# A change to a kernel

A Trainium2 kernel in Tile for eight cores. Each change is traced through the code before it is run; then its result is given, and at the end why.

## The inputs

From the reference program:

~~~python
kernel_name = 'mk_flamingo_gated_d1_seqx_r4_268c7f'
~~~

The reference program's inputs, by name, type and shape, before any split over the cores:

~~~text
x: bfloat16 [32, 128, 512]
ctx_2048: bfloat16 [32, 128, 512]
g_xattn: bfloat16 [1]
g_ffn: bfloat16 [1]
L0_xattn_q_w: bfloat16 [512, 512]
L0_xattn_q_b: bfloat16 [512]
L0_xattn_k_w: bfloat16 [512, 512]
L0_xattn_k_b: bfloat16 [512]
L0_xattn_v_w: bfloat16 [512, 512]
L0_xattn_v_b: bfloat16 [512]
L0_xattn_k_img_w: bfloat16 [512, 512]
L0_xattn_k_img_b: bfloat16 [512]
L0_xattn_v_img_w: bfloat16 [512, 512]
L0_xattn_v_img_b: bfloat16 [512]
L0_xattn_o_w: bfloat16 [512, 512]
L0_xattn_o_b: bfloat16 [512]
L0_xattn_norm_q_w: bfloat16 [512]
L0_xattn_norm_k_w: bfloat16 [512]
L0_xattn_norm_k_img_w: bfloat16 [512]
L0_ffn_gate_w: bfloat16 [512, 8]
L0_ffn_up_w: bfloat16 [512, 2048]
L0_ffn_down_w: bfloat16 [2048, 512]
L0_ffn_expert_weight: bfloat16 [512, 512]
L0_ffn_ln_gamma: bfloat16 [512]
L0_ffn_ln_beta: bfloat16 [512]
~~~

## The kernel

This version passes the check below.

~~~python
import concourse.bass as bass
import concourse.tile as tile
from concourse import mybir
from concourse.libnrt import (
    PhysicalAddress,
    get_dma_mask_from_physical,
    logical_to_physical_core_id,
)
from concourse.masks import make_identity
BF = mybir.dt.bfloat16
F32 = mybir.dt.float32
ACT = mybir.ActivationFunctionType
ALU = mybir.AluOpType
AX = mybir.AxisListType
ENG = mybir.EngineType
P = 128
D = 512
NB = 4
KC = 4
INTER = 2048
NI = INTER // P
def input_shard_spec():
    c8 = ("core_a", "core_b", "hbm")
    return {"x": (c8, None, None), "ctx_2048": (c8, None, None)}
def kernel(tc: tile.TileContext, ins: dict, outs: list) -> None:
    nc = tc.nc
    out = outs[0]
    pe, act, dve, pool, sp = nc.tensor, nc.scalar, nc.vector, nc.gpsimd, nc.sync
    with tc.tile_pool(name="const", bufs=1) as cst, tc.tile_pool(
        name="work", bufs=2
    ) as wk, tc.tile_pool(name="psum", bufs=1, space=bass.MemoryType.PSUM) as pp:
        def ps(name, tag):
            return pp.tile([P, 512], F32, tag=tag, name=name)
        def psb(name, tag):
            return pp.tile([P, 1024], BF, tag=tag, name=name)
        def ps2(name, tag):
            return pp.tile([P, 2, 512], F32, tag=tag, name=name)
        act.preload_act_table_set("natural_log_exp_and_others")
        ident = cst.tile([P, P], BF, name="ident")
        make_identity(nc, ident[:])
        ctx_s = wk.tile([P, NB, D], BF, name="ctx_s", tag="raw", bufs=4)
        x_s = cst.tile([P, NB, D], BF, name="x_s")
        wk_s = wk.tile([P, KC, D], BF, name="wk_s", tag="raw", bufs=4)
        wq_s = wk.tile([P, KC, D], BF, name="wq_s", tag="raw", bufs=4)
        wv_s = wk.tile([P, KC, D], BF, name="wv_s", tag="raw", bufs=4)
        wo_s = wk.tile([P, KC, D], BF, name="wo_s", tag="raw", bufs=4)
        we_s = cst.tile([P, KC, D], BF, name="we_s")
        up_s = cst.tile([P, KC, INTER], BF, name="up_s")
        dn_s = cst.tile([P, NI, D], BF, name="dn_s")
        gw_s = cst.tile([P, KC, 8], BF, name="gw_s")
        vec = cst.tile([20, P], BF, name="vec")
        bo_row = cst.tile([1, D], BF, name="bo_row")
        gam_b = cst.tile([P, D], BF, name="gam_b")
        bet_b = cst.tile([P, D], BF, name="bet_b")
        g_b = cst.tile([P, 2], BF, name="g_b")
        def wview(w):
            return w[:, :].rearrange("(k p) c -> p k c", p=P)
        def ldvec(q, i, n):
            q.dma_start(
                out=vec[4 * i : 4 * i + 4, :],
                in_=ins["L0_xattn_" + n][:].rearrange("(k p) -> k p", p=P),
            )
        xv = ins["x"][:, :, :].rearrange("b p c -> p b c")
        cxv = ins["ctx_2048"][:, :, :].rearrange("b p c -> p b c")
        wkv = wview(ins["L0_xattn_k_img_w"])
        sp.dma_start(out=ctx_s[:, 0:2], in_=cxv[:, 0:2])
        act.dma_start(out=wk_s[:, 0:2], in_=wkv[:, 0:2])
        sp.dma_start(out=ctx_s[:, 2:4], in_=cxv[:, 2:4])
        act.dma_start(out=wk_s[:, 2:4], in_=wkv[:, 2:4])
        ldvec(sp, 0, "q_b")
        ldvec(act, 1, "k_img_b")
        ldvec(sp, 2, "norm_q_w")
        ldvec(act, 3, "norm_k_img_w")
        ldvec(sp, 4, "v_img_b")
        sp.dma_start(out=x_s[:, 0:2], in_=xv[:, 0:2])
        sp.dma_start(out=x_s[:, 2:4], in_=xv[:, 2:4])
        sp.dma_start(out=wq_s[:], in_=wview(ins["L0_xattn_q_w"]))
        sp.dma_start(out=g_b[:, 0:1], in_=ins["g_xattn"][:].partition_broadcast(P))
        sp.dma_start(out=g_b[:, 1:2], in_=ins["g_ffn"][:].partition_broadcast(P))
        sp.dma_start(out=wv_s[:], in_=wview(ins["L0_xattn_v_img_w"]))
        sp.dma_start(out=bo_row[:], in_=ins["L0_xattn_o_b"][:].unsqueeze(0))
        sp.dma_start(out=wo_s[:], in_=wview(ins["L0_xattn_o_w"]))
        sp.dma_start(out=gam_b[:], in_=ins["L0_ffn_ln_gamma"][:].partition_broadcast(P))
        sp.dma_start(out=bet_b[:], in_=ins["L0_ffn_ln_beta"][:].partition_broadcast(P))
        upv = ins["L0_ffn_up_w"][:, :].rearrange("(k p) i -> p k i", p=P)
        for h in range(2):
            sp.dma_start(out=up_s[:, 2 * h : 2 * h + 2], in_=upv[:, 2 * h : 2 * h + 2])
        sp.dma_start(out=gw_s[:], in_=wview(ins["L0_ffn_gate_w"]))
        sp.dma_start(out=we_s[:], in_=wview(ins["L0_ffn_expert_weight"]))
        dnv = wview(ins["L0_ffn_down_w"])
        for h in range(2):
            sp.dma_start(out=dn_s[:, 8 * h : 8 * h + 8], in_=dnv[:, 8 * h : 8 * h + 8])
        onesms = cst.tile([P, P], BF, name="onesms")
        dve.memset(onesms[:], 1.0 / D)
        ones32 = cst.tile([P, 32], BF, name="ones32")
        dve.memset(ones32[:], 1.0)
        ones_row = cst.tile([1, P], BF, name="ones_row")
        dve.memset(ones_row[:], 1.0)
        eps5 = cst.tile([P, 1], F32, name="eps5")
        dve.memset(eps5[:], 1e-5)
        eps6 = cst.tile([P, 1], F32, name="eps6")
        dve.memset(eps6[:], 1e-6)
        selc = cst.tile([P, 4], F32, name="selc")
        dve.tensor_reduce(
            out=selc[:], in_=ident[:].rearrange("p (j t) -> p t j", t=32)[:, 0:4, :], axis=AX.X, op=ALU.add
        )
        sel = cst.tile([P, 4, P], BF, name="sel")
        for g in range(4):
            dve.tensor_copy(out=sel[:, g, :], in_=selc[:, g : g + 1].to_broadcast([P, P]))
        mneg = [cst.tile([P, 4, 32], BF, name=f"mneg{b}") for b in range(NB)]
        for b in range(NB):
            dve.memset(mneg[b][:], 0.0)
        tg = cst.tile([P, 2], F32, name="tg")
        tge = cst.tile([P, 2], F32, name="tge")
        cv = cst.tile([P, 20], F32, name="cv")
        bq, bk, nq, nk, bv = (cv[:, 4 * i : 4 * i + 4] for i in range(5))
        wprod = cst.tile([P, 4], F32, name="wprod")
        wbk = cst.tile([P, 4], F32, name="wbk")
        bvrep = cst.tile([P, KC, P], BF, name="bvrep")
        def evac(eng, o, i):
            if eng is act:
                act.copy(out=o, in_=i)
            else:
                eng.tensor_copy(out=o, in_=i)
        def TR(dst, src, k2, tag, eng):
            t = psb("tp", tag)
            for kk in range(2):
                for r in range(4):
                    k = 2 * k2 + kk
                    pe.transpose(
                        out=t[:, kk * 512 + r * P : kk * 512 + (r + 1) * P],
                        in_=src[:, r, k * P : (k + 1) * P],
                        identity=ident[:],
                    )
            evac(eng, dst[:, 2 * k2 : 2 * k2 + 2, :], t[:].rearrange("p (a b) -> p a b", a=2))
        def stats(src, mv):
            st = wk.tile([P, 6], F32, name="bnst", tag="bnst", bufs=4)
            dve.bn_stats(out=st[:], in_=src)
            dve.bn_aggr(out=mv, in_=st[:])
        def rsqrt(o, i, eps, tag):
            t = wk.tile(list(i.shape), F32, name="lnt", tag=tag, bufs=1)
            act.activation(out=t[:], in_=i, func=ACT.Ln, bias=eps)
            act.activation(out=o, in_=t[:], func=ACT.Exp, scale=-0.5)
        def wkt(name):
            return wk.tile([P, KC, D], BF, name=name, tag="T", bufs=4)
        ctxT, wkT, xnT, wqT = wkt("ctxT"), wkt("wkT"), wkt("xnT"), wkt("wqT")
        kT = cst.tile([P, 4, D], BF, name="kT")
        qT = cst.tile([P, 4, D], BF, name="qT")
        class Proj:
            def __init__(self, nm, wT, rhsT, bias, ev_scale, ev_bias, dstT, mstag):
                self.nm, self.wT, self.rhsT, self.bias = nm, wT, rhsT, bias
                self.ev_scale, self.ev_bias, self.dstT, self.mstag = ev_scale, ev_bias, dstT, mstag
                self.pre = wk.tile([P, 4, D], BF, name=nm + "pre", tag="qkpre", bufs=2)
                self.sq = {}
                self.bank = {}
            def mm(self, ob):
                if ob % 2 == 0:
                    self.bank[ob // 2] = ps2(self.nm + "p", ("s", "st")[ob // 2])
                pq = self.bank[ob // 2][:, ob % 2, :]
                for k in range(KC):
                    pe.matmul(
                        pq, self.wT[:, k, ob * P : (ob + 1) * P], self.rhsT[:, k, :],
                        start=(k == 0), stop=(k == KC - 1),
                    )
                sq = self.sq[ob] = wk.tile([P, D], BF, name=self.nm + "sq", tag="qksq", bufs=3)
                act.activation(out=sq[:], in_=pq, func=ACT.Square, bias=self.bias[:, ob : ob + 1])
                if self.ev_scale is None:
                    act.activation(
                        out=self.pre[:, ob, :], in_=pq, func=ACT.Identity, bias=self.ev_bias[:, ob : ob + 1]
                    )
                else:
                    act.activation(
                        out=self.pre[:, ob, :], in_=pq, func=ACT.Identity, bias=self.ev_bias[:, ob : ob + 1],
                        scale=self.ev_scale[:, ob : ob + 1],
                    )
            def ms(self, ob):
                if ob == 0:
                    self.pms = ps(self.nm + "ms", self.mstag)
                pe.matmul(self.pms[:], onesms[:], self.sq[ob][:], start=(ob == 0), stop=(ob == 3))
            def fin(self):
                self.r = wk.tile([P, D], BF, name=self.nm + "r", tag="qkr")
                rsqrt(self.r[:], self.pms[:], eps6[:], "lnqk")
            def mul(self, ob):
                dve.tensor_tensor(out=self.dstT[:, ob, :], in0=self.pre[:, ob, :], in1=self.r[:], op=ALU.mult)
        with tc.manual_schedule(engines={ENG.PE, ENG.DVE, ENG.Activation}):
            TR(ctxT, ctx_s, 0, "t", dve)
            TR(ctxT, ctx_s, 1, "po", act)
            TR(wkT, wk_s, 0, "ps", dve)
            TR(wkT, wk_s, 1, "m", act)
            pvec = psb("pvec", "t")
            pe.transpose(out=pvec[:, 0:20], in_=vec[:], identity=ident[0:20, 0:20])
            dve.tensor_copy(out=cv[:], in_=pvec[:, 0:20])
            dve.scalar_tensor_tensor(
                out=wprod[:], in0=nq, scalar=float(32 ** -0.5), in1=nk, op0=ALU.mult, op1=ALU.mult
            )
            dve.tensor_tensor(out=wbk[:], in0=wprod[:], in1=bk, op=ALU.mult)
            mv1 = cst.tile([P, NB, 2], F32, name="mv1")
            rs1 = cst.tile([P, NB], F32, name="rs1")
            xn = cst.tile([P, NB, D], BF, name="xn")
            K = Proj("k", wkT, ctxT, bk, wprod, wbk, kT, "po")
            Q = Proj("q", wqT, xnT, bq, None, bq, qT, "po")
            K.mm(0)
            for b in range(NB):
                stats(x_s[:, b, :], mv1[:, b, :])
            nm1 = cst.tile([P, NB], F32, name="nm1")
            dve.tensor_scalar(out=nm1[:], in0=mv1[:, :, 0], scalar1=-1.0, scalar2=None, op0=ALU.mult)
            K.mm(1)
            rsqrt(rs1[:], mv1[:, :, 1], eps5[:], "lns")
            for b in range(NB):
                pool.tensor_scalar(
                    out=xn[:, b, :], in0=x_s[:, b, :], scalar1=nm1[:, b : b + 1], scalar2=rs1[:, b : b + 1],
                    op0=ALU.add, op1=ALU.mult,
                )
            K.ms(0)
            K.mm(2)
            K.ms(1)
            TR(wqT, wq_s, 0, "ps", dve)
            K.mm(3)
            K.ms(2)
            TR(wqT, wq_s, 1, "m", dve)
            TR(xnT, xn, 0, "t", dve)
            K.ms(3)
            TR(xnT, xn, 1, "ps", dve)
            Q.mm(0)
            K.fin()
            for ob in range(4):
                K.mul(ob)
            Q.mm(1)
            Q.ms(0)
            Q.mm(2)
            Q.ms(1)
            wvT = wkt("wvT")
            TR(wvT, wv_s, 0, "t", dve)
            Q.mm(3)
            Q.ms(2)
            TR(wvT, wv_s, 1, "m", dve)
            Q.ms(3)
            V = cst.tile([P, NB, D], BF, name="V")
            def VP(b, tag, eng):
                pv = ps("pv", tag)
                for k in range(KC):
                    pe.matmul(
                        pv[:], ctxT[:, k, b * P : (b + 1) * P], wvT[:, k, :], start=(k == 0), stop=(k == KC - 1)
                    )
                evac(eng, V[:, b, :], pv[:])
            Q.fin()
            for ob in range(4):
                Q.mul(ob)
            VP(0, "ps", act)
            VP(1, "t", act)
            act.activation(out=tge[:], in_=g_b[:], func=ACT.Exp, scale=2.0)
            dve.tensor_scalar(out=tge[:], in0=tge[:], scalar1=1.0, scalar2=None, op0=ALU.add)
            dve.reciprocal(out=tge[:], in_=tge[:])
            dve.tensor_scalar(out=tg[:], in0=tge[:], scalar1=-2.0, scalar2=1.0, op0=ALU.mult, op1=ALU.add)
            for k in range(KC):
                pool.tensor_copy(out=bvrep[:, k, :], in_=bv[:, k : k + 1].to_broadcast([P, P]))
            woT = wkt("woT")
            brep = cst.tile([P, D], F32, name="brep")
            gam2 = cst.tile([P, D], BF, name="gam2")
            bet2 = cst.tile([P, D], BF, name="bet2")
            x1b = cst.tile([P, NB, D], F32, name="x1b")
            xn2T = cst.tile([P, KC, D], BF, name="xn2T")
            st_ = {}
            def S(u):
                b, jp = divmod(u, 2)
                bs = slice(b * P, (b + 1) * P)
                s = st_["s", u] = ps2("s", "s")
                for g in range(4):
                    for jj in range(2):
                        j = 2 * jp + jj
                        rows = slice(32 * j, 32 * j + 32)
                        pe.matmul(
                            s[:, jj, g * P : (g + 1) * P], qT[rows, g, bs], kT[rows, g, bs],
                            start=True, stop=True, tile_position=(32 * j, 0),
                        )
            def MX(u):
                b, jp = divmod(u, 2)
                dve.tensor_reduce(
                    out=mneg[b][:, 2 * jp : 2 * jp + 2, 0:4],
                    in_=st_["s", u][:].rearrange("p a (g k) -> p a g k", g=4),
                    axis=AX.X, op=ALU.max, negate=True,
                )
            def M(u):
                b, jp = divmod(u, 2)
                rows = slice(64 * jp, 64 * jp + 64)
                pm = psb("pm", "t")
                pe.transpose(
                    out=pm[:, 0:P], in_=mneg[b][:].rearrange("p j t -> p (j t)"), identity=ident[:]
                )
                mT = st_["mT", u] = wk.tile([P, P], BF, name="mT", tag="mT")
                act.copy(out=mT[rows, :], in_=pm[rows, 0:P])
            def ST(u):
                b, jp = divmod(u, 2)
                bs = slice(b * P, (b + 1) * P)
                if jp == 0:
                    st_["PT", b] = wk.tile([P, 4, D], BF, name="PT", tag="qkpre", bufs=2)
                st = ps2("st", "st")
                mT = st_["mT", u]
                for g in range(4):
                    for jj in range(2):
                        j = 2 * jp + jj
                        rows = slice(32 * j, 32 * j + 32)
                        pe.matmul(
                            st[:, jj, g * P : (g + 1) * P], kT[rows, g, bs], qT[rows, g, bs],
                            start=True, stop=False, tile_position=(32 * j, 0),
                        )
                    for jj in range(2):
                        j = 2 * jp + jj
                        rows = slice(32 * j, 32 * j + 32)
                        pe.matmul(
                            st[:, jj, g * P : (g + 1) * P], sel[rows, g, :], mT[rows, :],
                            start=False, stop=True, tile_position=(32 * j, 0),
                        )
                act.activation(out=st_["PT", b][:, 2 * jp : 2 * jp + 2, :], in_=st[:], func=ACT.Exp)
            def PV(u):
                b, jp = divmod(u, 2)
                if jp == 0:
                    st_["psm", b] = ps("psm", "ps")
                    st_["po", b] = ps("po", "po")
                psm, po, PT = st_["psm", b], st_["po", b], st_["PT", b]
                for jj in range(2):
                    j = 2 * jp + jj
                    rows = slice(32 * j, 32 * j + 32)
                    pe.matmul(psm[rows, :], ones32[:], PT[:, j, :], start=True, stop=True, tile_position=(0, 32 * j))
                for g in range(4):
                    for jj in range(2):
                        j = 2 * jp + jj
                        h = 4 * g + j
                        rows = slice(32 * j, 32 * j + 32)
                        pe.matmul(
                            po[rows, g * P : (g + 1) * P], V[:, b, h * 32 : h * 32 + 32],
                            PT[:, j, g * P : (g + 1) * P], start=True, stop=True, tile_position=(0, 32 * j),
                        )
            def N1(b):
                rsum = st_["rsum", b] = wk.tile([P, D], F32, name="rsum", tag="rsum")
                act.activation(out=rsum[:], in_=st_["psm", b][:], func=ACT.Ln)
                act.activation(out=rsum[:], in_=rsum[:], func=ACT.Exp, scale=-1.0)
                xb = st_["xb", b] = wk.tile([P, D], F32, name="xb", tag="xb")
                pool.tensor_tensor(out=xb[:], in0=x_s[:, b, :], in1=brep[:], op=ALU.add)
            def N2(b):
                aT = st_["aT", b] = wk.tile([P, D], BF, name="aT", tag="aT")
                dve.tensor_tensor(out=aT[:], in0=st_["po", b][:], in1=st_["rsum", b][:], op=ALU.mult)
            def O(b):
                pout = st_["pout", b] = ps("pout", "m")
                aT = st_["aT", b]
                for g in range(4):
                    pe.matmul(pout[:], aT[:, g * P : (g + 1) * P], woT[:, g, :], start=(g == 0), stop=(g == 3))
            def X1(b):
                x1 = st_["x1", b] = wk.tile([P, D], F32, name="x1", tag="x1")
                dve.scalar_tensor_tensor(
                    out=x1[:], in0=st_["pout", b][:], scalar=tg[:, 0:1], in1=st_["xb", b][:],
                    op0=ALU.mult, op1=ALU.add,
                )
                mv = wk.tile([P, 2], F32, name="mv2", tag="mv2")
                nm = wk.tile([P, 1], F32, name="nm2", tag="nm2")
                rs = wk.tile([P, 1], F32, name="rs2", tag="rs2")
                stats(x1[:], mv[:])
                dve.tensor_scalar(out=nm[:], in0=mv[:, 0:1], scalar1=-1.0, scalar2=None, op0=ALU.mult)
                rsqrt(rs[:], mv[:, 1:2], eps5[:], "lnx")
                xn2 = st_["xn2", b] = wk.tile([P, D], BF, name="xn2", tag="xn2")
                pool.tensor_scalar(
                    out=xn2[:], in0=x1[:], scalar1=nm[:], scalar2=rs[:], op0=ALU.add, op1=ALU.mult
                )
                pool.tensor_tensor(out=x1b[:, b, :], in0=x1[:], in1=bet2[:], op=ALU.add)
            def X2(b, eng, tag="t"):
                xn2 = st_["xn2", b]
                t = psb("tp2", tag)
                for k in range(KC):
                    pe.transpose(out=t[:, k * P : (k + 1) * P], in_=xn2[:, k * P : (k + 1) * P], identity=ident[:])
                evac(eng, xn2T[:, :, b * P : (b + 1) * P], t[:, 0:512].rearrange("p (k q) -> p k q", k=KC))
            fin = cst.tile([P, NB, D], BF, name="fin")
            recv = cst.tile([P, NB, 7, D], BF, name="recv")
            hT = cst.tile([P, NI, D], BF, name="hT")
            sc = cst.tile([P, NB], F32, name="sc")
            def UP(half, i0, n, tag):
                hs = slice(half * 256, half * 256 + 256)
                ph = pp.tile([P, n, 256], F32, tag=tag, name="ph")
                for ii in range(n):
                    i = i0 + ii
                    for k in range(KC):
                        pe.matmul(
                            ph[:, ii, :], up_s[:, k, i * P : (i + 1) * P], xn2T[:, k, hs],
                            start=(k == 0), stop=(k == KC - 1),
                        )
                rl = wk.tile([P, n, 256], BF, name="rl", tag="rl", bufs=2)
                act.activation(out=rl[:], in_=ph[:], func=ACT.Relu)
                dve.tensor_tensor(out=hT[:, i0 : i0 + n, hs], in0=rl[:], in1=rl[:], op=ALU.mult)
            def GE(b, tg1, tg2):
                bs = slice(b * P, (b + 1) * P)
                pg = ps("pg", tg1)
                for k in range(KC):
                    pe.matmul(pg[:, 0:8], xn2T[:, k, bs], gw_s[:, k, :], start=(k == 0), stop=(k == KC - 1))
                m8 = wk.tile([P, 8], F32, name="m8", tag="m8")
                dve.max(out=m8[:], in_=pg[:, 0:8])
                dve.tensor_tensor(out=sc[:, b : b + 1], in0=m8[:, 0:1], in1=m8[:, 1:2], op=ALU.add)
                py = ps("py", tg2)
                for k in range(KC):
                    pe.matmul(py[:], xn2T[:, k, bs], we_s[:, k, :], start=(k == 0), stop=(k == KC - 1))
                ysb = st_["ysb", b] = wk.tile([P, D], F32, name="ysb", tag="ysb")
                act.activation(out=ysb[:], in_=py[:], func=ACT.Copy, scale=sc[:, b : b + 1])
            def DN(b, tag):
                bs = slice(b * P, (b + 1) * P)
                pd = st_["pd", b] = ps("pd", tag)
                for i in range(NI):
                    pe.matmul(pd[:], hT[:, i, bs], dn_s[:, i, :], start=(i == 0), stop=(i == NI - 1))
            def FIN(b):
                y = wk.tile([P, D], F32, name="y", tag="y")
                dve.tensor_tensor(out=y[:], in0=st_["pd", b][:], in1=st_["ysb", b][:], op=ALU.add)
                mv = wk.tile([P, 2], F32, name="mv3", tag="mv3")
                rs = wk.tile([P, 1], F32, name="rs3", tag="rs3")
                stats(y[:], mv[:])
                rsqrt(rs[:], mv[:, 1:2], eps5[:], "lny")
                dve.scalar_tensor_tensor(
                    out=y[:], in0=y[:], scalar=mv[:, 0:1], in1=gam2[:], op0=ALU.subtract, op1=ALU.mult
                )
                dve.scalar_tensor_tensor(
                    out=fin[:, b, :], in0=y[:], scalar=rs[:], in1=x1b[:, b, :], op0=ALU.mult, op1=ALU.add
                )
            S(0)
            MX(0)
            TR(woT, wo_s, 0, "m", act)
            M(0)
            S(1)
            MX(1)
            TR(woT, wo_s, 1, "po", act)
            ST(0)
            pbias = ps("pbias", "m")
            for k in range(KC):
                pe.matmul(pbias[:], bvrep[:, k, :], woT[:, k, :], start=(k == 0), stop=False)
            pe.matmul(pbias[:], ones_row[:], bo_row[:], start=False, stop=True)
            act.activation(out=brep[:], in_=pbias[:], func=ACT.Copy, scale=tg[:, 0:1])
            pool.tensor_scalar(
                out=gam2[:], in0=gam_b[:], scalar1=tg[:, 1:2], scalar2=1.0, op0=ALU.mult, op1=ALU.mult
            )
            pool.tensor_scalar(
                out=bet2[:], in0=bet_b[:], scalar1=tg[:, 1:2], scalar2=1.0, op0=ALU.mult, op1=ALU.mult
            )
            M(1)
            S(2)
            MX(2)
            VP(2, "m", dve)
            ST(1)
            PV(0)
            M(2)
            S(3)
            MX(3)
            VP(3, "m", dve)
            PV(1)
            ST(2)
            N1(0)
            M(3)
            S(4)
            N2(0)
            MX(4)
            ST(3)
            PV(2)
            O(0)
            X1(0)
            M(4)
            S(5)
            MX(5)
            PV(3)
            ST(4)
            N1(1)
            X2(0, dve)
            M(5)
            S(6)
            N2(1)
            MX(6)
            ST(5)
            PV(4)
            O(1)
            X1(1)
            M(6)
            S(7)
            MX(7)
            PV(5)
            ST(6)
            N1(2)
            X2(1, dve)
            M(7)
            N2(2)
            UP(0, 0, 4, "s")
            ST(7)
            PV(6)
            O(2)
            X1(2)
            UP(0, 4, 2, "t")
            PV(7)
            N1(3)
            UP(0, 6, 4, "st")
            N2(3)
            X2(2, dve)
            O(3)
            X1(3)
            UP(0, 10, 4, "s")
            UP(0, 14, 2, "m")
            X2(3, dve)
            GE(0, "t", "po")
            DN(0, "ps")
            GE(1, "t", "m")
            FIN(0)
            DN(1, "po")
            UP(1, 0, 4, "s")
            FIN(1)
            UP(1, 4, 4, "st")
            UP(1, 8, 4, "s")
            UP(1, 12, 4, "st")
            GE(2, "t", "m")
            GE(3, "t", "ps")
            DN(2, "po")
            FIN(2)
            DN(3, "s")
            FIN(3)
        outv = out[:, :, :].rearrange("(r b) p c -> p b r c", r=8)
        with tc.collective(replica_groups=[list(range(8))], shared_outs=[recv[:]], sems=NB) as cc:
            for b in range(NB):
                for arm in tc.SwitchCoreId([ENG.Pool, ENG.SP], n=128):
                    base = arm.logical - arm.logical % 8
                    rank = arm.logical % 8
                    phys = [logical_to_physical_core_id(base + r) for r in range(8)]
                    tgt = PhysicalAddress.from_phys(phys[0])
                    if rank == 0:
                        if b == 0:
                            cc.wait_entry_barrier(synchronizes=[])
                        inc = sum(bin(get_dma_mask_from_physical(phys[r], phys[0])).count("1") for r in range(1, 8))
                        cc.wait_inc(cc.sems[b], inc, acquire=[recv[:, b]])
                        sp.dma_start(out=outv[:, b, 0, :], in_=fin[:, b, :])
                        sp.dma_start(out=outv[:, b, 1:8, :], in_=recv[:, b])
                    else:
                        mask = get_dma_mask_from_physical(phys[rank], phys[0])
                        cc.remote_dma(
                            recv[:, b, rank - 1, :], fin[:, b, :], remote_sem=cc.sems[b],
                            dma_engine_mask=mask, pid=tgt.pnc, routing_id=tgt.rid,
                        )
~~~

## The check

Each version is built for the chip and then run in the instruction-level simulator with its race detector on. The run must end, and the outputs must be finite and agree with the reference within bounds. A version can fail by a data race, a semaphore race, a deadlock, NaN or inf, wrong values, a read of memory that it has not written, or a refusal by the build. The simulator fills memory that was never written with NaN and refuses most reads of bytes that still belong to an earlier tile. Tile gives a tile its slot at its first write; tiles of one tag take their slots in the order in which the code first writes them, while other ready work may be reordered; a deadlock over slots is found when the kernel is built.

## Change 1, to the kernel above

~~~diff
--- before.py
+++ after.py
@@ -38,9 +38,9 @@
         act.preload_act_table_set("natural_log_exp_and_others")
         ident = cst.tile([P, P], BF, name="ident")
         make_identity(nc, ident[:])
-        ctx_s = wk.tile([P, NB, D], BF, name="ctx_s", tag="raw", bufs=4)
         x_s = cst.tile([P, NB, D], BF, name="x_s")
         wk_s = wk.tile([P, KC, D], BF, name="wk_s", tag="raw", bufs=4)
+        ctx_s = wk.tile([P, NB, D], BF, name="ctx_s", tag="raw", bufs=4)
         wq_s = wk.tile([P, KC, D], BF, name="wq_s", tag="raw", bufs=4)
         wv_s = wk.tile([P, KC, D], BF, name="wv_s", tag="raw", bufs=4)
         wo_s = wk.tile([P, KC, D], BF, name="wo_s", tag="raw", bufs=4)
@@ -65,21 +65,21 @@
         wkv = wview(ins["L0_xattn_k_img_w"])
         sp.dma_start(out=ctx_s[:, 0:2], in_=cxv[:, 0:2])
         act.dma_start(out=wk_s[:, 0:2], in_=wkv[:, 0:2])
-        sp.dma_start(out=ctx_s[:, 2:4], in_=cxv[:, 2:4])
-        act.dma_start(out=wk_s[:, 2:4], in_=wkv[:, 2:4])
+        sp.dma_start(out=wk_s[:, 2:4], in_=wkv[:, 2:4])
+        act.dma_start(out=x_s[:, 0:2], in_=xv[:, 0:2])
         ldvec(sp, 0, "q_b")
         ldvec(act, 1, "k_img_b")
         ldvec(sp, 2, "norm_q_w")
         ldvec(act, 3, "norm_k_img_w")
         ldvec(sp, 4, "v_img_b")
-        sp.dma_start(out=x_s[:, 0:2], in_=xv[:, 0:2])
+        sp.dma_start(out=wq_s[:], in_=wview(ins["L0_xattn_q_w"]))
+        sp.dma_start(out=wv_s[:], in_=wview(ins["L0_xattn_v_img_w"]))
+        sp.dma_start(out=ctx_s[:, 2:4], in_=cxv[:, 2:4])
         sp.dma_start(out=x_s[:, 2:4], in_=xv[:, 2:4])
-        sp.dma_start(out=wq_s[:], in_=wview(ins["L0_xattn_q_w"]))
+        sp.dma_start(out=wo_s[:], in_=wview(ins["L0_xattn_o_w"]))
         sp.dma_start(out=g_b[:, 0:1], in_=ins["g_xattn"][:].partition_broadcast(P))
         sp.dma_start(out=g_b[:, 1:2], in_=ins["g_ffn"][:].partition_broadcast(P))
-        sp.dma_start(out=wv_s[:], in_=wview(ins["L0_xattn_v_img_w"]))
         sp.dma_start(out=bo_row[:], in_=ins["L0_xattn_o_b"][:].unsqueeze(0))
-        sp.dma_start(out=wo_s[:], in_=wview(ins["L0_xattn_o_w"]))
         sp.dma_start(out=gam_b[:], in_=ins["L0_ffn_ln_gamma"][:].partition_broadcast(P))
         sp.dma_start(out=bet_b[:], in_=ins["L0_ffn_ln_beta"][:].partition_broadcast(P))
         upv = ins["L0_ffn_up_w"][:, :].rearrange("(k p) i -> p k i", p=P)
@@ -133,6 +133,16 @@
                         identity=ident[:],
                     )
             evac(eng, dst[:, 2 * k2 : 2 * k2 + 2, :], t[:].rearrange("p (a b) -> p a b", a=2))
+        def TRh(dst, src, h, tag, eng):
+            t = psb("tp", tag)
+            for k in range(KC):
+                for r in range(2):
+                    pe.transpose(
+                        out=t[:, k * 256 + r * P : k * 256 + (r + 1) * P],
+                        in_=src[:, 2 * h + r, k * P : (k + 1) * P],
+                        identity=ident[:],
+                    )
+            evac(eng, dst[:, :, h * 256 : h * 256 + 256], t[:].rearrange("p (a b) -> p a b", a=KC))
         def stats(src, mv):
             st = wk.tile([P, 6], F32, name="bnst", tag="bnst", bufs=4)
             dve.bn_stats(out=st[:], in_=src)
@@ -142,51 +152,55 @@
             act.activation(out=t[:], in_=i, func=ACT.Ln, bias=eps)
             act.activation(out=o, in_=t[:], func=ACT.Exp, scale=-0.5)
         def wkt(name):
-            return wk.tile([P, KC, D], BF, name=name, tag="T", bufs=4)
+            return wk.tile([P, KC, D], BF, name=name, tag="T", bufs=6)
         ctxT, wkT, xnT, wqT = wkt("ctxT"), wkt("wkT"), wkt("xnT"), wkt("wqT")
         kT = cst.tile([P, 4, D], BF, name="kT")
         qT = cst.tile([P, 4, D], BF, name="qT")
         class Proj:
-            def __init__(self, nm, wT, rhsT, bias, ev_scale, ev_bias, dstT, mstag):
+            def __init__(self, nm, h, wT, rhsT, bias, ev_scale, ev_bias, dstT):
                 self.nm, self.wT, self.rhsT, self.bias = nm, wT, rhsT, bias
-                self.ev_scale, self.ev_bias, self.dstT, self.mstag = ev_scale, ev_bias, dstT, mstag
-                self.pre = wk.tile([P, 4, D], BF, name=nm + "pre", tag="qkpre", bufs=2)
-                self.sq = {}
-                self.bank = {}
-            def mm(self, ob):
-                if ob % 2 == 0:
-                    self.bank[ob // 2] = ps2(self.nm + "p", ("s", "st")[ob // 2])
-                pq = self.bank[ob // 2][:, ob % 2, :]
-                for k in range(KC):
-                    pe.matmul(
-                        pq, self.wT[:, k, ob * P : (ob + 1) * P], self.rhsT[:, k, :],
-                        start=(k == 0), stop=(k == KC - 1),
-                    )
-                sq = self.sq[ob] = wk.tile([P, D], BF, name=self.nm + "sq", tag="qksq", bufs=3)
-                act.activation(out=sq[:], in_=pq, func=ACT.Square, bias=self.bias[:, ob : ob + 1])
-                if self.ev_scale is None:
-                    act.activation(
-                        out=self.pre[:, ob, :], in_=pq, func=ACT.Identity, bias=self.ev_bias[:, ob : ob + 1]
-                    )
-                else:
-                    act.activation(
-                        out=self.pre[:, ob, :], in_=pq, func=ACT.Identity, bias=self.ev_bias[:, ob : ob + 1],
-                        scale=self.ev_scale[:, ob : ob + 1],
-                    )
-            def ms(self, ob):
-                if ob == 0:
-                    self.pms = ps(self.nm + "ms", self.mstag)
-                pe.matmul(self.pms[:], onesms[:], self.sq[ob][:], start=(ob == 0), stop=(ob == 3))
-            def fin(self):
-                self.r = wk.tile([P, D], BF, name=self.nm + "r", tag="qkr")
-                rsqrt(self.r[:], self.pms[:], eps6[:], "lnqk")
-            def mul(self, ob):
-                dve.tensor_tensor(out=self.dstT[:, ob, :], in0=self.pre[:, ob, :], in1=self.r[:], op=ALU.mult)
+                self.ev_scale, self.ev_bias, self.dstT = ev_scale, ev_bias, dstT
+                self.hs = slice(h * 256, h * 256 + 256)
+                self.pre = wk.tile([P, 4, 256], BF, name=nm + "pre", tag="qkpre", bufs=3)
+                self.sq = wk.tile([P, 4, 256], BF, name=nm + "sq", tag="qksq", bufs=2)
+            def mm(self, c, tag):
+                pq = ps(self.nm + "p", tag)
+                for oo in range(2):
+                    ob = 2 * c + oo
+                    for k in range(KC):
+                        pe.matmul(
+                            pq[:, oo * 256 : oo * 256 + 256], self.wT[:, k, ob * P : (ob + 1) * P],
+                            self.rhsT[:, k, self.hs], start=(k == 0), stop=(k == KC - 1),
+                        )
+                for oo in range(2):
+                    ob = 2 * c + oo
+                    src = pq[:, oo * 256 : oo * 256 + 256]
+                    act.activation(out=self.sq[:, ob, :], in_=src, func=ACT.Square, bias=self.bias[:, ob : ob + 1])
+                    if self.ev_scale is None:
+                        dve.tensor_scalar(
+                            out=self.pre[:, ob, :], in0=src, scalar1=self.ev_bias[:, ob : ob + 1], scalar2=None,
+                            op0=ALU.add,
+                        )
+                    else:
+                        dve.tensor_scalar(
+                            out=self.pre[:, ob, :], in0=src, scalar1=self.ev_scale[:, ob : ob + 1],
+                            scalar2=self.ev_bias[:, ob : ob + 1], op0=ALU.mult, op1=ALU.add,
+                        )
+            def ms(self, tag):
+                pms = ps(self.nm + "ms", tag)
+                for ob in range(4):
+                    pe.matmul(pms[:, 0:256], onesms[:], self.sq[:, ob, :], start=(ob == 0), stop=(ob == 3))
+                self.r = wk.tile([P, 256], BF, name=self.nm + "r", tag="qkr")
+                rsqrt(self.r[:], pms[:, 0:256], eps6[:], "lnqk")
+            def mul(self):
+                dve.tensor_tensor(
+                    out=self.dstT[:, :, self.hs], in0=self.pre[:],
+                    in1=self.r[:].unsqueeze(1).to_broadcast([P, 4, 256]), op=ALU.mult,
+                )
         with tc.manual_schedule(engines={ENG.PE, ENG.DVE, ENG.Activation}):
-            TR(ctxT, ctx_s, 0, "t", dve)
-            TR(ctxT, ctx_s, 1, "po", act)
-            TR(wkT, wk_s, 0, "ps", dve)
-            TR(wkT, wk_s, 1, "m", act)
+            TRh(ctxT, ctx_s, 0, "t", dve)
+            TR(wkT, wk_s, 0, "m", dve)
+            TR(wkT, wk_s, 1, "po", act)
             pvec = psb("pvec", "t")
             pe.transpose(out=pvec[:, 0:20], in_=vec[:], identity=ident[0:20, 0:20])
             dve.tensor_copy(out=cv[:], in_=pvec[:, 0:20])
@@ -195,46 +209,38 @@
             )
             dve.tensor_tensor(out=wbk[:], in0=wprod[:], in1=bk, op=ALU.mult)
             mv1 = cst.tile([P, NB, 2], F32, name="mv1")
+            nm1 = cst.tile([P, NB], F32, name="nm1")
             rs1 = cst.tile([P, NB], F32, name="rs1")
             xn = cst.tile([P, NB, D], BF, name="xn")
-            K = Proj("k", wkT, ctxT, bk, wprod, wbk, kT, "po")
-            Q = Proj("q", wqT, xnT, bq, None, bq, qT, "po")
-            K.mm(0)
-            for b in range(NB):
-                stats(x_s[:, b, :], mv1[:, b, :])
-            nm1 = cst.tile([P, NB], F32, name="nm1")
-            dve.tensor_scalar(out=nm1[:], in0=mv1[:, :, 0], scalar1=-1.0, scalar2=None, op0=ALU.mult)
-            K.mm(1)
-            rsqrt(rs1[:], mv1[:, :, 1], eps5[:], "lns")
-            for b in range(NB):
-                pool.tensor_scalar(
-                    out=xn[:, b, :], in0=x_s[:, b, :], scalar1=nm1[:, b : b + 1], scalar2=rs1[:, b : b + 1],
-                    op0=ALU.add, op1=ALU.mult,
-                )
-            K.ms(0)
-            K.mm(2)
-            K.ms(1)
-            TR(wqT, wq_s, 0, "ps", dve)
-            K.mm(3)
-            K.ms(2)
-            TR(wqT, wq_s, 1, "m", dve)
-            TR(xnT, xn, 0, "t", dve)
-            K.ms(3)
-            TR(xnT, xn, 1, "ps", dve)
-            Q.mm(0)
-            K.fin()
-            for ob in range(4):
-                K.mul(ob)
-            Q.mm(1)
-            Q.ms(0)
-            Q.mm(2)
-            Q.ms(1)
+            def LN1(h):
+                hb = slice(2 * h, 2 * h + 2)
+                for b in (2 * h, 2 * h + 1):
+                    stats(x_s[:, b, :], mv1[:, b, :])
+                dve.tensor_scalar(
+                    out=nm1[:, hb], in0=mv1[:, hb, 0], scalar1=-1.0, scalar2=None, op0=ALU.mult
+                )
+                rsqrt(rs1[:, hb], mv1[:, hb, 1], eps5[:], "lns")
+                for b in (2 * h, 2 * h + 1):
+                    pool.tensor_scalar(
+                        out=xn[:, b, :], in0=x_s[:, b, :], scalar1=nm1[:, b : b + 1], scalar2=rs1[:, b : b + 1],
+                        op0=ALU.add, op1=ALU.mult,
+                    )
+            K0 = Proj("k", 0, wkT, ctxT, bk, wprod, wbk, kT)
+            Q0 = Proj("q", 0, wqT, xnT, bq, None, bq, qT)
+            LN1(0)
+            K0.mm(0, "s")
+            K0.mm(1, "st")
+            TR(wqT, wq_s, 0, "m", act)
+            TR(wqT, wq_s, 1, "po", dve)
+            K0.ms("ps")
+            TRh(xnT, xn, 0, "t", dve)
+            K0.mul()
             wvT = wkt("wvT")
-            TR(wvT, wv_s, 0, "t", dve)
-            Q.mm(3)
-            Q.ms(2)
-            TR(wvT, wv_s, 1, "m", dve)
-            Q.ms(3)
+            TR(wvT, wv_s, 0, "m", act)
+            Q0.mm(0, "s")
+            Q0.mm(1, "st")
+            TR(wvT, wv_s, 1, "po", dve)
+            Q0.ms("ps")
             V = cst.tile([P, NB, D], BF, name="V")
             def VP(b, tag, eng):
                 pv = ps("pv", tag)
@@ -243,17 +249,11 @@
                         pv[:], ctxT[:, k, b * P : (b + 1) * P], wvT[:, k, :], start=(k == 0), stop=(k == KC - 1)
                     )
                 evac(eng, V[:, b, :], pv[:])
-            Q.fin()
-            for ob in range(4):
-                Q.mul(ob)
-            VP(0, "ps", act)
-            VP(1, "t", act)
-            act.activation(out=tge[:], in_=g_b[:], func=ACT.Exp, scale=2.0)
-            dve.tensor_scalar(out=tge[:], in0=tge[:], scalar1=1.0, scalar2=None, op0=ALU.add)
-            dve.reciprocal(out=tge[:], in_=tge[:])
-            dve.tensor_scalar(out=tg[:], in0=tge[:], scalar1=-2.0, scalar2=1.0, op0=ALU.mult, op1=ALU.add)
-            for k in range(KC):
-                pool.tensor_copy(out=bvrep[:, k, :], in_=bv[:, k : k + 1].to_broadcast([P, P]))
+            VP(0, "m", act)
+            Q0.mul()
+            LN1(1)
+            K1 = Proj("k", 1, wkT, ctxT, bk, wprod, wbk, kT)
+            Q1 = Proj("q", 1, wqT, xnT, bq, None, bq, qT)
             woT = wkt("woT")
             brep = cst.tile([P, D], F32, name="brep")
             gam2 = cst.tile([P, D], BF, name="gam2")
@@ -293,7 +293,7 @@
                 b, jp = divmod(u, 2)
                 bs = slice(b * P, (b + 1) * P)
                 if jp == 0:
-                    st_["PT", b] = wk.tile([P, 4, D], BF, name="PT", tag="qkpre", bufs=2)
+                    st_["PT", b] = wk.tile([P, 4, D], BF, name="PT", tag="PT")
                 st = ps2("st", "st")
                 mT = st_["mT", u]
                 for g in range(4):
@@ -370,39 +370,47 @@
                 evac(eng, xn2T[:, :, b * P : (b + 1) * P], t[:, 0:512].rearrange("p (k q) -> p k q", k=KC))
             fin = cst.tile([P, NB, D], BF, name="fin")
             recv = cst.tile([P, NB, 7, D], BF, name="recv")
-            hT = cst.tile([P, NI, D], BF, name="hT")
             sc = cst.tile([P, NB], F32, name="sc")
-            def UP(half, i0, n, tag):
-                hs = slice(half * 256, half * 256 + 256)
-                ph = pp.tile([P, n, 256], F32, tag=tag, name="ph")
+            def UP(b, i0, n, tag):
+                bs = slice(b * P, (b + 1) * P)
+                ph = pp.tile([P, n, P], F32, tag=tag, name="ph")
+                if i0 == 0:
+                    st_["hT", b] = wkt("hT")
+                hT = st_["hT", b][:].rearrange("p k (j t) -> p (k j) t", t=P)
                 for ii in range(n):
                     i = i0 + ii
                     for k in range(KC):
                         pe.matmul(
-                            ph[:, ii, :], up_s[:, k, i * P : (i + 1) * P], xn2T[:, k, hs],
+                            ph[:, ii, :], up_s[:, k, i * P : (i + 1) * P], xn2T[:, k, bs],
                             start=(k == 0), stop=(k == KC - 1),
                         )
-                rl = wk.tile([P, n, 256], BF, name="rl", tag="rl", bufs=2)
+                rl = wk.tile([P, n, P], BF, name="rl", tag="rl", bufs=2)
                 act.activation(out=rl[:], in_=ph[:], func=ACT.Relu)
-                dve.tensor_tensor(out=hT[:, i0 : i0 + n, hs], in0=rl[:], in1=rl[:], op=ALU.mult)
-            def GE(b, tg1, tg2):
+                dve.tensor_tensor(out=hT[:, i0 : i0 + n, :], in0=rl[:], in1=rl[:], op=ALU.mult)
+            def GA(b, tag):
                 bs = slice(b * P, (b + 1) * P)
-                pg = ps("pg", tg1)
+                pg = ps("pg", tag)
                 for k in range(KC):
                     pe.matmul(pg[:, 0:8], xn2T[:, k, bs], gw_s[:, k, :], start=(k == 0), stop=(k == KC - 1))
                 m8 = wk.tile([P, 8], F32, name="m8", tag="m8")
                 dve.max(out=m8[:], in_=pg[:, 0:8])
                 dve.tensor_tensor(out=sc[:, b : b + 1], in0=m8[:, 0:1], in1=m8[:, 1:2], op=ALU.add)
-                py = ps("py", tg2)
+            def EX(b, tag):
+                bs = slice(b * P, (b + 1) * P)
+                py = ps("py", tag)
                 for k in range(KC):
                     pe.matmul(py[:], xn2T[:, k, bs], we_s[:, k, :], start=(k == 0), stop=(k == KC - 1))
-                ysb = st_["ysb", b] = wk.tile([P, D], F32, name="ysb", tag="ysb")
+                ysb = st_["ysb", b] = wk.tile([P, D], BF, name="ysb", tag="ysb", bufs=4)
                 act.activation(out=ysb[:], in_=py[:], func=ACT.Copy, scale=sc[:, b : b + 1])
-            def DN(b, tag):
+            def DN(b, tag, i0, n):
                 bs = slice(b * P, (b + 1) * P)
-                pd = st_["pd", b] = ps("pd", tag)
-                for i in range(NI):
-                    pe.matmul(pd[:], hT[:, i, bs], dn_s[:, i, :], start=(i == 0), stop=(i == NI - 1))
+                if i0 == 0:
+                    st_["pd", b] = ps("pd", tag)
+                hT = st_["hT", b][:].rearrange("p k (j t) -> p (k j) t", t=P)
+                for i in range(i0, i0 + n):
+                    pe.matmul(
+                        st_["pd", b][:], hT[:, i, :], dn_s[:, i, :], start=(i == 0), stop=(i == NI - 1)
+                    )
             def FIN(b):
                 y = wk.tile([P, D], F32, name="y", tag="y")
                 dve.tensor_tensor(out=y[:], in0=st_["pd", b][:], in1=st_["ysb", b][:], op=ALU.add)
@@ -416,101 +424,152 @@
                 dve.scalar_tensor_tensor(
                     out=fin[:, b, :], in0=y[:], scalar=rs[:], in1=x1b[:, b, :], op0=ALU.mult, op1=ALU.add
                 )
+            def PB():
+                act.activation(out=tge[:], in_=g_b[:], func=ACT.Exp, scale=2.0)
+                dve.tensor_scalar(out=tge[:], in0=tge[:], scalar1=1.0, scalar2=None, op0=ALU.add)
+                dve.reciprocal(out=tge[:], in_=tge[:])
+                dve.tensor_scalar(out=tg[:], in0=tge[:], scalar1=-2.0, scalar2=1.0, op0=ALU.mult, op1=ALU.add)
+                pbias = ps("pbias", "m")
+                for k in range(KC):
+                    pe.matmul(pbias[:], bvrep[:, k, :], woT[:, k, :], start=(k == 0), stop=False)
+                pe.matmul(pbias[:], ones_row[:], bo_row[:], start=False, stop=True)
+                act.activation(out=brep[:], in_=pbias[:], func=ACT.Copy, scale=tg[:, 0:1])
+                pool.tensor_scalar(
+                    out=gam2[:], in0=gam_b[:], scalar1=tg[:, 1:2], scalar2=1.0, op0=ALU.mult, op1=ALU.mult
+                )
+                pool.tensor_scalar(
+                    out=bet2[:], in0=bet_b[:], scalar1=tg[:, 1:2], scalar2=1.0, op0=ALU.mult, op1=ALU.mult
+                )
+            for k in range(KC):
+                pool.tensor_copy(out=bvrep[:, k, :], in_=bv[:, k : k + 1].to_broadcast([P, P]))
+            def k1ms():
+                K1.ms("t")
+                K1.mul()
+            def q1ms():
+                Q1.ms("t")
+                Q1.mul()
+            fillers = [
+                lambda: TRh(ctxT, ctx_s, 1, "t", dve),
+                lambda: VP(1, "m", act),
+                lambda: K1.mm(0, "m"),
+                lambda: TRh(xnT, xn, 1, "t", act),
+                lambda: K1.mm(1, "m"),
+                lambda: TR(woT, wo_s, 0, "t", act),
+                lambda: Q1.mm(0, "m"),
+                k1ms,
+                lambda: TR(woT, wo_s, 1, "t", dve),
+                lambda: Q1.mm(1, "m"),
+                PB,
+                q1ms,
+                lambda: VP(2, "m", act),
+                lambda: VP(3, "m", act),
+            ]
+            def F(n=1):
+                for _ in range(n):
+                    if fillers:
+                        fillers.pop(0)()
             S(0)
             MX(0)
-            TR(woT, wo_s, 0, "m", act)
+            F(3)
             M(0)
             S(1)
             MX(1)
-            TR(woT, wo_s, 1, "po", act)
+            F()
             ST(0)
-            pbias = ps("pbias", "m")
-            for k in range(KC):
-                pe.matmul(pbias[:], bvrep[:, k, :], woT[:, k, :], start=(k == 0), stop=False)
-            pe.matmul(pbias[:], ones_row[:], bo_row[:], start=False, stop=True)
-            act.activation(out=brep[:], in_=pbias[:], func=ACT.Copy, scale=tg[:, 0:1])
-            pool.tensor_scalar(
-                out=gam2[:], in0=gam_b[:], scalar1=tg[:, 1:2], scalar2=1.0, op0=ALU.mult, op1=ALU.mult
-            )
-            pool.tensor_scalar(
-                out=bet2[:], in0=bet_b[:], scalar1=tg[:, 1:2], scalar2=1.0, op0=ALU.mult, op1=ALU.mult
-            )
+            F(2)
             M(1)
             S(2)
             MX(2)
-            VP(2, "m", dve)
+            F()
             ST(1)
+            F()
             PV(0)
+            F()
             M(2)
             S(3)
             MX(3)
-            VP(3, "m", dve)
+            F()
+            ST(2)
             PV(1)
-            ST(2)
             N1(0)
+            N2(0)
+            F(2)
             M(3)
             S(4)
-            N2(0)
             MX(4)
-            ST(3)
-            PV(2)
             O(0)
             X1(0)
+            ST(3)
+            F()
+            PV(2)
             M(4)
             S(5)
             MX(5)
+            F()
+            ST(4)
             PV(3)
-            ST(4)
             N1(1)
+            N2(1)
             X2(0, dve)
+            UPc = [lambda b=b, c=c: UP(b, 4 * c, 4, "m") for b in range(2) for c in range(4)]
+            UPc[0]()
             M(5)
             S(6)
-            N2(1)
             MX(6)
-            ST(5)
-            PV(4)
             O(1)
             X1(1)
+            ST(5)
+            UPc[1]()
+            PV(4)
             M(6)
             S(7)
             MX(7)
+            GA(0, "t")
+            UPc[2]()
+            ST(6)
+            UPc[3]()
             PV(5)
-            ST(6)
             N1(2)
+            N2(2)
             X2(1, dve)
+            EX(0, "m")
             M(7)
-            N2(2)
-            UP(0, 0, 4, "s")
-            ST(7)
-            PV(6)
+            UP(1, 0, 4, "s")
             O(2)
             X1(2)
-            UP(0, 4, 2, "t")
+            ST(7)
+            GA(1, "t")
+            UP(1, 4, 4, "s")
+            PV(6)
+            UP(1, 8, 4, "m")
             PV(7)
             N1(3)
-            UP(0, 6, 4, "st")
             N2(3)
+            UP(1, 12, 4, "s")
             X2(2, dve)
+            EX(1, "st")
             O(3)
             X1(3)
-            UP(0, 10, 4, "s")
-            UP(0, 14, 2, "m")
+            DN(0, "ps", 0, 16)
+            FIN(0)
+            UP(2, 0, 4, "s")
             X2(3, dve)
-            GE(0, "t", "po")
-            DN(0, "ps")
-            GE(1, "t", "m")
-            FIN(0)
-            DN(1, "po")
-            UP(1, 0, 4, "s")
+            UP(2, 4, 4, "st")
+            UP(2, 8, 4, "m")
+            UP(2, 12, 4, "s")
+            DN(1, "po", 0, 16)
             FIN(1)
-            UP(1, 4, 4, "st")
-            UP(1, 8, 4, "s")
-            UP(1, 12, 4, "st")
-            GE(2, "t", "m")
-            GE(3, "t", "ps")
-            DN(2, "po")
+            GA(2, "t")
+            UP(3, 0, 4, "m")
+            UP(3, 4, 4, "st")
+            EX(2, "s")
+            GA(3, "t")
+            UP(3, 8, 4, "m")
+            UP(3, 12, 4, "st")
+            EX(3, "s")
+            DN(2, "ps", 0, 16)
             FIN(2)
-            DN(3, "s")
+            DN(3, "po", 0, 16)
             FIN(3)
         outv = out[:, :, :].rearrange("(r b) p c -> p b r c", r=8)
         with tc.collective(replica_groups=[list(range(8))], shared_outs=[recv[:]], sems=NB) as cc:
~~~

### Trace

1. The hunks in order.
 - `raw` tag: the `tile()` calls of `wk_s` and `ctx_s` swap. DMAs are reordered: `x_s[:, 0:2]` goes to the Activation queue, `ctx_s[:, 2:4]` goes later, and `wo_s` goes before `g_b`.
 - `TRh` is new. It transposes two row blocks into `dst[:, :, h*256:...]`.
 - `T` goes from 4 to 6 buffers. `Proj` becomes half-width, with `qkpre` at 3 buffers and `qksq` at 2.
 - The front end runs half 0 only. `LN1(h)` replaces the statistics loop. The `tg` chain and `pbias` leave their old places.
 - `PT` gets its own tag. `hT` becomes a per-block tile of tag `T`. `GE` splits into `GA` and `EX`. `ysb` becomes bf16 with 4 buffers.
 - `PB()` now holds the writes of `tg`, `brep`, `gam2` and `bet2`. A list `fillers` is consumed by `F(n)`.
 - The main schedule is rewritten around `F`, `UPc`, `GA`, `EX` and `DN`.

2. `raw` has four slots and five tiles. First writes run `ctx_s`, `wk_s`, `wq_s`, `wv_s`, `wo_s`. Could `wo_s` wait for ever on the first slot? The last read of `ctx_s` is `TRh(ctxT, ctx_s, 1, "t", dve)`, filler 1, popped right after `MX(0)`. Up to there the code needs `wk_s`, `wq_s`, `wv_s`, `vec`, `x_s` and `ctx_s`. All of their DMAs stand before `wo_s` in the code, and `g_b` is read only in `PB`. No cycle forms, whichever of the early slots `wo_s` receives.

3. `TRh` geometry: per k the output columns are `k*256 + r*P`, so 4×256 = 1024 bf16 fill one 2 KiB bank. The evacuation views it as `a=4`, b=256, and writes `dst[:, :, h*256 : h*256+256]`. This agrees with the layout `[c, token]` that `TR` gives, half by half.

4. `Proj.mm(c, tag)`: two 256-column groups share one bank. Group oo=0 finishes all four k before oo=1 starts. The Trainium skill's PSUM page says a starting matmul clears the written-bits of the whole bank but not its data, so the finished group's values survive. `ms` accumulates all four `ob` in one group. The new VectorE operation reads one PSUM tensor plus `[P, 1]` scalars, which is legal.

5. Slots of the projections. `qkpre` has three: K0, Q0, K1, and Q1 takes K0's after `K0.mul()`. `qksq` has two: K1 follows `K0.ms`, and Q1 follows `Q0.ms`. Both releases stand earlier in the code than S(0), while K1 and Q1 first write in the fillers. These close.

6. `T` has six slots: `ctxT`, `wkT`, `wqT`, `xnT`, `wvT`, `woT`. The seventh, `hT` of block 0, first appears at `UPc[0]()`. Which fillers have run by then? The pops need counting by hand.
 - after `MX(0)`, `F(3)`: 1 `TRh ctxT`, 2 `VP(1)`, 3 `K1.mm(0)`
 - after `MX(1)`, `F()`: 4 `TRh xnT`
 - after `ST(0)`, `F(2)`: 5 `K1.mm(1)`, 6 `TR woT 0`
 - after `MX(2)`, `F()`: 7 `Q1.mm(0)`
 - after `ST(1)`, `F()`: 8 `k1ms`
 - after `PV(0)`, `F()`: 9 `TR woT 1`
 - after `MX(3)`, `F()`: 10 `Q1.mm(1)`
 - after `N2(0)`, `F(2)`: 11 `PB`, 12 `q1ms`
 - after `ST(3)`, `F()`: 13 `VP(2)`
 - after `MX(5)`, `F()`: 14 `VP(3)`
 So all fourteen precede `UPc[0]()`, and five of the six slots are out of use by then. The four `hT` tiles fit.

7. Do the consumers follow their fillers?
 - `S(4)` reads `kT`, `qT` columns 256:384, written in 8 and 12. It follows them.
 - `PV(2)` reads `V[:, 1]` from filler 2; `PV(4)` reads `V[:, 2]` from 13; `PV(6)` reads `V[:, 3]` from 14. All are in order.
 - `O(0)` reads `woT` from 6 and 9. In order.
 - `X1(0)` reads `tg` and `bet2`, written in 11. In order.
 - `N1(0)` contains `pool.tensor_tensor(out=xb[:], in0=x_s[:, b, :], in1=brep[:], op=ALU.add)`. It stands in `ST(2)`, `PV(1)`, `N1(0)`, `N2(0)`, `F(2)`. Does anything write `brep` before it?

8. The only writer of `brep` is `act.activation(out=brep[:], in_=pbias[:], func=ACT.Copy, scale=tg[:, 0:1])`, which now lies inside `PB`. The old code ran it after `ST(0)`, long before its `N1(0)`. Ten fillers have been popped when `N1(0)` is traced: 3+1+2+1+1+1+1 = 10. `PB` is the eleventh. So the read of `brep` precedes its first write in the code.

9. Could the scheduler repair this by reordering? Dependencies are taken from the order in which the code makes accesses. A read followed by a write is a write-after-read, so the write in `PB` is made to follow the read. Pool's freedom to reorder does not reverse that. `brep` is a `bufs=1` tile of `cst` under its own name and has no earlier contents. The read in `N1(0)` therefore touches memory that nobody wrote, on every schedule. `N1(1)` and later come after `PB` and are sound.

10. Remaining places.
 - PSUM tag `ps`: `psm` of block 1 is first written at `PV(2)`, after `N1(0)` reads block 0's. `po` is released by `N2(0)`. No filler between `PV(0)` and `N2(0)` uses either tag.
 - Tag `m`: each user is evacuated before the next in code, `pout` by `X1`, `ph` by the Relu.
 - Tag `s` at `UP(1, 0, 4, "s")` follows `MX(7)`; `st` at `EX(1, "st")` follows `ST(7)`.
 - `DN(0, "ps", 0, 16)` follows `N1(3)`; `DN(2, "ps", ...)` follows `FIN(0)`.
 - SBUF: dropping the 16 KiB `hT` pays for two more `T` slots (8 KiB) and `PT` (8 KiB); the other changes are small.
 - The collective block is unchanged.

11. Weighing: tags, slots and PSUM banks show no cycle, and operand rules show no refusal. The one certain fault is `N1(0)` reading `brep` one pop before `PB` writes it. NaN in block 0's `xb` would be only the consequence if the bytes were let through; the read itself comes first. The forecast is a read of memory never written.

Verdict before the run: it reads memory that it has not written, or goes out of bounds (chance of passing: 3 in 100).

### Result

The version read memory that it had not written, or went out of bounds.

~~~text
concourse.bass_interp.WorkerFailure: Worker process crashed during simulation: 1 (exit code 1), 2 (exit code 1), 3 (exit code 1), 4 (exit code 1), 5 (exit code 1), 6 (exit code 1), 7 (exit code 1), 8 (exit code 1)
Worker 1 raised RuntimeError: Attempt to read data for sbuf tensor brep_390 (id: 70) accessed memory that's uninitialized
(The other workers' errors are in this exception's `raised`, and on stderr.)
~~~

## Trying a fix

Step 8 found this fault: `brep_390` in the message is the tile `brep`, read by `N1(0)` after ten pops, while its writer `PB` is the eleventh. The repair can pop `PB` before `N1(0)`; moving one of the two pops in `F(2)` there suffices and keeps `q1ms` in place.

~~~diff
--- before.py
+++ after.py
@@ -492,7 +492,8 @@
             ST(2)
             PV(1)
+            F()
             N1(0)
             N2(0)
-            F(2)
+            F()
             M(3)
             S(4)
~~~

`brep` is now written before any `N1` reads it, and the pop count stays fourteen before `UPc[0]()`. `q1ms` still precedes `S(4)`. `PB` uses tag `m`, whose last user `Q1.mm(1)` is evacuated, and `woT` is complete after pop nine. No tile or byte is added. The remaining risk is a second fault behind the first, such as a wrong value in the later schedule; a recount of the consumers shows none. Chance of passing: 90 in 100.

The patched version passed the check.

The pass confirms that popping `PB` before `N1(0)` is enough in the simulator; the patched version was not run on a chip. The patch cures the fault: `brep` is filled before it is read. The Activation work of `N1(0)` and the VectorE work of `N2(0)` now stand behind that of `PB` in the code. Swapping `PB` with the `Q1.mm(1)` entry in `fillers` would also put the write first (not run).

## Why change 1 failed

Tile records dependencies in the order in which the code makes accesses. A read traced before the only write becomes a write-after-read, which holds the write back instead of making the read wait. Before the change the write stood after `ST(0)`, ahead of `N1(0)`.

By the code a chip would be harmed too: block 0 would add whatever bytes lay there into `xb`, then `x1` and the output (not run).

The trace in hindsight. Steps 7 to 9 decided it and hold: the read in `N1(0)`, the single writer inside `PB`, the ten pops, and the dependency direction that no scheduling reverses. The message confirms the tensor and the kind of fault. The pass of the patched version, which moves one pop, bears out for the simulator the conclusions of steps 2 to 6 and 10 that slots, banks and space bring no failure. Step 1 is wrong in one detail on which nothing rests: the front end does not run half 0 only, since `LN1(1)` also stands before `S(0)`.

To carry over. When a block of setup writes is moved into a list of deferred calls, count the pops up to the first reader of each tile it writes, because a read traced before its writer is ordered ahead of that write and gets unwritten bytes, or the older contents where the tile was written before.
